# A change to a kernel

A Trainium2 kernel in raw Bass. Each change is traced through the code before it is run; then its result is given, and at the end why.

## The inputs

From the reference program:

~~~python
kernel_name = 'mk_cond_resid_d1_seqx_r2_3a38c0'
_drawn_inputs = setup_inputs
def setup_inputs(seed: int=0):
    np.random.seed(seed)
    _w = jnp.asarray
    def _rec_inputs():
        import jax
        import jax.numpy as jnp
        _rk = jax.random.key(seed)
        x = -0.0003929 + 0.9999 * jax.random.normal(jax.random.fold_in(_rk, 1), (8, 1024, 512), jnp.float32)
        _lenS = 1024 - jax.random.randint(jax.random.fold_in(_rk, 7), (8,), 0, max(1, 1024 // 4) + 1, jnp.int32)
        _lenS2 = 1024 - jax.random.randint(jax.random.fold_in(_rk, 8), (8,), 0, max(1, 1024 // 4) + 1, jnp.int32)
        itok_BxS_2_50255 = jax.random.randint(jax.random.fold_in(_rk, 11), (8, 1024), 2, 25128, jnp.int32)
        cond_1024 = -0.00920427 + 1.00102 * jax.random.normal(jax.random.fold_in(_rk, 12), (8, 512), jnp.float32)
        return (x, itok_BxS_2_50255, cond_1024)
    x, itok_BxS_2_50255, cond_1024 = _rec_inputs()
    def _L0_cond_setup():
        import jax, jax.numpy as jnp
        import numpy as np
        HASH_PRIME = 5099
        MIN_CAPACITY = 4
        key = jax.random.key(seed)
        ks = jax.random.split(key, 8)
        B, T, D, F, E = (8, 1024, 512, 1024, 16)
        return {'x': jax.random.normal(ks[0], (B, T, D), dtype=jnp.float32), 'token_ids': jax.random.randint(ks[1], (B, T), 0, 50257, dtype=jnp.int32), 'shift_state': jax.random.normal(ks[2], (B, D), dtype=jnp.float32), 'time_maa_k': jax.random.uniform(ks[3], (D,), dtype=jnp.float32), 'time_maa_r': jax.random.uniform(ks[4], (D,), dtype=jnp.float32), 'w_recept': jax.random.normal(ks[5], (D, D), dtype=jnp.float32) * 0.02, 'w_key': jax.random.normal(ks[6], (E, D, F), dtype=jnp.float32) * 0.02, 'w_value': jax.random.normal(ks[7], (E, F, D), dtype=jnp.float32) * 0.02}
    _L0_cond_all = _L0_cond_setup()
    _L0_cond_in = {k: v for k, v in _L0_cond_all.items() if k in ('time_maa_k', 'time_maa_r', 'w_recept', 'w_key', 'w_value')}
    del _L0_cond_all
    return {'x': x, 'itok_BxS_2_50255': itok_BxS_2_50255, 'cond_1024': cond_1024, 'L0_cond_time_maa_k': _L0_cond_in['time_maa_k'], 'L0_cond_time_maa_r': _L0_cond_in['time_maa_r'], 'L0_cond_w_recept': _L0_cond_in['w_recept'], 'L0_cond_w_key': _L0_cond_in['w_key'], 'L0_cond_w_value': _L0_cond_in['w_value']}
def setup_inputs(seed=0):
    import zlib
    import numpy as np
    out = dict(_drawn_inputs(seed))
    spreads = {}
    factors = {'cond_1024': 8.0, 'L0_cond_time_maa_r': 8.0, 'L0_cond_w_recept': 6.101}
    for name, (base, spread) in spreads.items():
        noise = np.random.default_rng([zlib.crc32(name.encode()), seed]).standard_normal(out[name].shape)
        drawn = base * np.exp(spread * noise) if base else spread * noise
        out[name] = jnp.asarray(drawn.astype(out[name].dtype))
    for name, factor in factors.items():
        out[name] = (out[name] * factor).astype(out[name].dtype)
    return out
~~~

## The kernel

This version passes the check below. Parts that the changes do not touch are left out, as marked.

~~~python
import math
from contextlib import ExitStack
import concourse.bass as bass
from concourse import mybir
F32 = mybir.dt.float32
F32R = mybir.dt.float32r
BF16 = mybir.dt.bfloat16
I32 = mybir.dt.int32
ALU = mybir.AluOpType
ACT = mybir.ActivationFunctionType
AX_X = mybir.AxisListType.X
HASH_PRIME = 5099
P = 128
RAW_SLOTS = 3
H_SLOTS = 3
X_SLOTS = 3
BLOCK = 32
MIX_SLOTS = 5
JB = 2
def moe_token_shift(nc, x, pairs, xs_t, ids, maa_k, maa_r, w_recept_t, w_key, w_value, out, gates):
    B, T = ids.shape
    E, D, F = w_key.shape
    N = B * T
    C = N // E
    J = N // P
    ST = C // P
    A = N // P
    G = N // C
    Q = P // BLOCK
    DQ = D // Q
    SB = C // BLOCK
    GB = T // C
    JG = J // JB
    KD, KF = D // P, F // P
    assert E & (E - 1) == 0 and E * C == N and T & (T - 1) == 0 and T % J == 0 and T % C == 0
    assert D == 512 and F == 2 * D and ST == KD == Q == 4 and KF == 8 and G == 16
    assert DQ == KD * BLOCK
    unhash = pow(HASH_PRIME, -1, E)
    CHUNK = F
    FPC = CHUNK // D
    NCH = KD + KF // FPC
    N_CONST = 8
    PE_COUNT, PE_DROP, PE_INVERT, PE_SPREAD = 12, 22, 41, 44
    DVE_ROUTE = (6, 8, 14, 16, 18, 19, 24, 25, 26, 28, 29, 30, 32, 33, 34, 36, 37, 42, 45)
    HALF = C // 2
    WARM = 8
    SIG_AFTER = [g * KD + min(5 + g, 2 * KD - 1) for g in range(G)]
    FIRST_XK = (60, 61, 62, 63)
    FIRST_KEY = (46, 49, 52, 55)
    with ExitStack() as ctx:
        def sb(name, shape, dt):
            return ctx.enter_context(nc.sbuf_tensor(name, shape, dt))
        def psum(name):
            return ctx.enter_context(nc.psum_tensor(name, [P, 512], F32))
        def sem(name):
            return ctx.enter_context(nc.semaphore(name))
        ident = sb("ident", [P, P], F32)
        maar = sb("maar", [P, KD], F32)
        keep_r = sb("keep_r", [P, KD], F32)
        maak = sb("maak", [P, KD], F32)
        sigmoid_table = sb("sigmoid_table", [P, 1], F32)
        mask = sb("mask", [P, A], F32)
        row_tok = sb("row_tok", [P, A], I32)
        row_pair = sb("row_pair", [P, E * SB], I32)
        raw = sb("raw", [P, RAW_SLOTS, CHUNK], F32)
        gate = sb("gate", [P, ST, D], F32)
        phase1_words = []
        with ExitStack() as phase1:
            def p1(name, shape, dt=F32):
                phase1_words.append(math.prod(shape[1:]))
                return phase1.enter_context(nc.sbuf_tensor(name, shape, dt))
# ... lines 72 to 75 left out
            mix = p1("mix", [P, MIX_SLOTS, C])
            xr_hi = p1("xr_hi", [P, 2, KD, C], F32R)
            xr_lo = p1("xr_lo", [P, 2, KD, C], F32R)
        pair_odd = sb("pair_odd", [P, SB, 2 * DQ], F32)
        wv_hi = sb("wv_hi", [P, KF, D], F32R)
        wv_lo = sb("wv_lo", [P, KF, D], F32R)
        hid = sb("hid", [P, H_SLOTS, C], F32)
        h_hi = sb("h_hi", [P, KF, C], F32R)
        h_lo = sb("h_lo", [P, KF, C], F32R)
        sb("phase1_rest", [P, sum(phase1_words) - 4 * KF * C - H_SLOTS * C - SB * 2 * DQ], F32)
        with ExitStack() as routing:
            def rt(name, shape, dt=F32):
                return routing.enter_context(nc.sbuf_tensor(name, shape, dt))
# ... lines 89 to 96 left out
            totals = rt("totals", [P, E], BF16)
            drop_total = rt("drop_total", [P, 1], BF16)
            index_b = rt("index_b", [P, P, JB], BF16)
            index_j = rt("index_j", [P, J], BF16)
            oh_b = rt("oh_b", [P, JG, P, JB], BF16)
            oh_a = rt("oh_a", [P, JG, A, JB], BF16)
            oh_aw = rt("oh_aw", [P, JG, 2, A, JB], BF16)
            b_b = rt("b_b", [P, J], BF16)
            a_b = rt("a_b", [P, J], BF16)
            wide = {name: rt(name, [P, J], dt) for name, dt in (
                ("id_i", I32), ("id_low", I32), ("id_low_b", BF16), ("e_i", I32), ("e_f", F32),
                ("slot_keep", F32), ("within", F32), ("keep", F32), ("drop", F32), ("drop_cum", F32),
                ("drop_rank", F32), ("slot_drop", F32), ("slot_diff", F32), ("slot_i", I32),
# ... lines 110 to 113 left out
            empty = rt("empty", [P, E])
            empty_incl = rt("empty_incl", [P, E])
            empty_excl = rt("empty_excl", [P, E])
            lane = rt("lane", [P, 1])
            slot_pos = rt("slot_pos", [P, ST])
            select = rt("select", [P, Q, Q, BLOCK])
            lane_i = rt("lane_i", [P, 1], I32)
            quarter_i = rt("quarter_i", [P, 1], I32)
            quarter = rt("quarter", [P, 1])
            tok_j = rt("tok_j", [P, A])
            tok_f = rt("tok_f", [P, A])
            zeros = rt("zeros", [P, P + C], BF16)
        id_i = wide["id_i"][:, :]
        wk_hi = sb("wk_hi", [P, KD, F], F32R)
        wk_lo = sb("wk_lo", [P, KD, F], F32R)
        xrow = sb("xrow", [P, ST, D], F32)
        pair_even = sb("pair_even", [P, SB, 2 * DQ], F32)
        prev_t = sb("prev_t", [P, 2, C], F32)
        cur_t = sb("cur_t", [P, 2, C], F32)
        xk_hi = sb("xk_hi", [P, KD, C], F32R)
        xk_lo = sb("xk_lo", [P, KD, C], F32R)
        pair = [pair_even, pair_odd]
        group_gate = [gate, wr_raw]
        acc = [psum(f"acc{i}") for i in range(4)]
        rt_bank = psum("rt_bank")
        count_ps = rt_bank[:, 0:2 * E]
        drop_ps = rt_bank[:, 2 * E:2 * E + 1]
        inv_ps = rt_bank[:, P:P + 2 * A]
        tok_ps = rt_bank[:, 2 * P:2 * P + Q * A]
        s_ids = sem("s_ids")
        s_maak = sem("s_maak")
        s_wrec = [sem(f"s_wrec{k}") for k in range(KD)]
# ... lines 146 to 156 left out
        s_xg = [sem(f"s_xg{b}") for b in range(X_SLOTS)]
        s_store = [sem(f"s_store{b}") for b in range(2)]
        s_cur = [sem(f"s_cur{t}") for t in range(ST)]
        s_pair = [sem(f"s_pair{b}") for b in range(2)]
        s_gat = [sem(f"s_gat{t}") for t in range(ST)]
        s_scat = [sem(f"s_scat{t}") for t in range(ST)]
        s_zero = sem("s_zero")
        s_ident = sem("s_ident")
        s_table = sem("s_table")
        s_const = sem("s_const")
        s_index = sem("s_index")
        s_route = sem("s_route")
        s_totals = sem("s_totals")
        s_drops = sem("s_drops")
        s_count = sem("s_count")
        s_oh = sem("s_oh")
        s_inv = sem("s_inv")
        s_tok = sem("s_tok")
        s_spread = sem("s_spread")
        s_rows = sem("s_rows")
        s_wrhi = sem("s_wrhi")
        s_wrlo = sem("s_wrlo")
        s_hi_right = sem("s_hi_right")
        s_mix = sem("s_mix")
# ... lines 181 to 186 left out
        s_block = sem("s_block")
# ... lines 188 to 201 left out
        def _(sp):
            def load_group(g, k):
                first = g * C + g // GB
                rows = slice(k * P, (k + 1) * P)
                if g == 0 and k == 0:
                    sp.dma_start(xT[:, 0, 0, 1 + HALF:1 + C], xs_t[rows, 1 + HALF:1 + C]).then_inc(
                        s_x[0][0], 16)
                else:
                    sp.dma_start(xT[:, g % X_SLOTS, k, :],
                                 xs_t[rows, first:first + 1 + C]).then_inc(s_x[g % X_SLOTS][k], 16)
            def load_whole_group(g):
                sp.wait_ge(s_mix, KD * (g - X_SLOTS + 1))
                first = g * C + g // GB
                sp.dma_start(xT[:, g % X_SLOTS, :, :],
                             xs_t[:, first:first + 1 + C].rearrange("(k p) n -> p k n", p=P)).then_inc(
                                 s_xg[g % X_SLOTS], 16)
            def store_gates(g):
                sp.wait_ge(s_sig, (g + 1) * ST)
                sp.dma_start(gates[g * C:(g + 1) * C, :].rearrange("(t p) d -> p t d", p=P),
                             group_gate[g % 2][:, :, :]).then_inc(s_store[g % 2], 16)
            key = w_key.rearrange("e (k p) f -> e k p f", p=P)
            value = w_value.rearrange("e (c i p) d -> e c p i d", p=P, i=FPC)
            def load_weight(n):
                e, c = divmod(n, NCH)
                if n >= RAW_SLOTS:
                    sp.wait_ge(s_wlo, n - RAW_SLOTS + 1)
                slot = raw[:, n % RAW_SLOTS, :]
                if c < KD:
                    sp.dma_start(slot, key[e, c]).then_inc(s_raw[n % RAW_SLOTS], 16)
                else:
                    sp.dma_start(slot.rearrange("p (i d) -> p i d", i=FPC),
                                 value[e, c - KD]).then_inc(s_raw[n % RAW_SLOTS], 16)
            def load_w_recept(k):
                sp.dma_start(wr_raw[:, k, :], w_recept_t[k * P:(k + 1) * P, :]).then_inc(s_wrec[k], 16)
            sp.dma_start(xT[:, 0, 0, 0:1 + HALF], xs_t[0:P, 0:1 + HALF]).then_inc(s_x_left, 16)
            load_w_recept(0)
            load_group(0, 0)
            for k in range(1, KD):
                load_group(0, k)
                load_w_recept(k)
            for k in range(KD):
                load_group(1, k)
            sp.dma_start(id_i, ids.rearrange("b (q j) -> (b q) j", j=J)).then_inc(s_ids, 16)
            sp.dma_start(maak[:, :], maa_k[:, :]).then_inc(s_maak, 16)
            for k in range(KD):
                load_group(2, k)
            for g in range(G):
                if g == 3:
                    for n in range(RAW_SLOTS):
                        load_weight(n)
                if g + X_SLOTS < G:
                    load_whole_group(g + X_SLOTS)
                for c in range(KD):
                    if FIRST_KEY[c] // KD == g:
                        load_weight(RAW_SLOTS + c)
                store_gates(g)
            for n in range(RAW_SLOTS + KD, E * NCH):
                load_weight(n)
        @block.gpsimd
        def _(pool):
            small_ints = {"allow_small_or_imprecise_dtypes": True}
            pool.memset(ident[:, :], 0.0).then_inc(s_zero, 1)
            pool.wait_ge(s_zero, 1)
            pool.affine_select(out=ident[:, :], in_=ident[:, :], compare_op=ALU.not_equal, fill=1.0,
                               base=0, pattern=[[-1, P]], channel_multiplier=1).then_inc(s_ident, 1)
            pool.iota(residue[:, :], [[unhash, E]], base=0, channel_multiplier=0).then_inc(s_table, 1)
            pool.wait_ge(s_maar, 16)
            pool.tensor_scalar(keep_r[:, :], maar[:, :], -1.0, 1.0, ALU.mult, ALU.add).then_inc(s_keep, 1)
            pool.wait_ge(s_mix_left, 1)
            pool.tensor_copy(xr_hi[:, 0, 0, 0:HALF], mix[:, 0, 0:HALF]).then_inc(s_hi_left, 1)
            pool.wait_ge(s_mix, 1)
            pool.tensor_copy(xr_hi[:, 0, 0, HALF:C], mix[:, 0, HALF:C]).then_inc(s_hi_right, 1)
            pool.memset(segment[:, :, :], 1.0).then_inc(s_zero, 1)
            pool.wait_ge(s_zero, 2)
            pool.memset(segment[:, :, 0:1], 0.0).then_inc(s_table, 1)
            pool.memset(tri[:, :], 1.0).then_inc(s_zero, 1)
            pool.memset(ones[:, :], 1.0).then_inc(s_const, 1)
            pool.wait_ge(s_zero, 3)
            pool.affine_select(out=tri[:, :], in_=tri[:, :], compare_op=ALU.is_gt, fill=0.0,
                               base=0, pattern=[[1, P]], channel_multiplier=-1).then_inc(s_const, 1)
            pool.iota(slot_base[:, :], [[C, E]], base=-1, channel_multiplier=0,
                      **small_ints).then_inc(s_const, 1)
            pool.memset(wide["ones_j"][:, :], 1.0).then_inc(s_const, 1)
            pool.iota(lane[:, :], [[0, 1]], base=0, channel_multiplier=1,
                      **small_ints).then_inc(s_const, 1)
            pool.iota(lane_i[:, :], [[0, 1]], base=0, channel_multiplier=1).then_inc(s_const, 1)
            pool.iota(slot_pos[:, :], [[P, ST]], base=0, channel_multiplier=1,
                      **small_ints).then_inc(s_const, 1)
            pool.iota(index_j[:, :], [[1, J]], base=0, channel_multiplier=0,
                      **small_ints).then_inc(s_const, 1)
            pool.iota(index_b[:, :, :], [[1, P], [0, JB]], base=0, channel_multiplier=0,
                      **small_ints).then_inc(s_index, 1)
            def gather(table, e, t, rows, dst, s):
                a = e * ST + t
                pool.indirect_dma_start(dst, None, table,
                                        bass.IndirectOffsetOnAxis(rows[:, a:a + 1], 0)).then_inc(s, 16)
            def gather_cur(e, t):
                if e > 0:
                    pool.wait_ge(s_scat[t], 16 * e)
                gather(x, e, t, row_tok, xrow[:, t, :], s_cur[t])
            def gather_gate(e, t):
                if e > 0:
                    pool.wait_ge(s_res, (e - 1) * ST + t + 1)
                gather(gates, e, t, row_tok, gate[:, t, :], s_gat[t])
            def gather_pairs(e):
                if e >= 2:
                    pool.wait_ge(s_block, 2 * KD * (e - 1))
                for i in range(SB):
                    a = e * SB + i
                    pool.indirect_dma_start(pair[e % 2][:, i, :], None, pairs,
                                            bass.IndirectOffsetOnAxis(row_pair[:, a:a + 1], 0)).then_inc(
                                                s_pair[e % 2], 16)
            def scatter(e, t):
                a = e * ST + t
                pool.wait_ge(s_res, e * ST + t + 1)
                pool.indirect_dma_start(out, bass.IndirectOffsetOnAxis(row_tok[:, a:a + 1], 0),
                                        xrow[:, t, :], None).then_inc(s_scat[t], 16)
            pool.wait_ge(s_rows, 1)
            gather_pairs(0)
            for t in range(ST):
                gather_cur(0, t)
            pool.wait_ge(s_mix, G * KD)
            gather_pairs(1)
            for b in range(2):
                pool.wait_ge(s_store[b], 16 * (G // 2))
            for t in range(ST):
                gather_gate(0, t)
            for e in range(E):
                if e + 2 < E:
                    gather_pairs(e + 2)
                for t in range(ST):
                    scatter(e, t)
                    if e + 1 < E:
# ... lines 335 to 343 left out
        def weight_dst(n, key, value):
            c = n % NCH
            return key[:, c, :] if c < KD else value[:, (c - KD) * FPC:(c - KD + 1) * FPC, :].rearrange(
                "p i d -> p (i d)")
        @block.scalar
        def _(act):
# ... lines 350 to 362 left out
            def split_xr(n):
                g, k = divmod(n, KD)
                act.wait_ge(s_mix, n + 1)
                if g >= 2:
                    act.wait_ge(s_R, ST * (g - 1))
                act.copy(xr_hi[:, g % 2, k, :], mix[:, n % MIX_SLOTS, :]).then_inc(s_rhi, 1)
            def sigmoids(g):
                for t in range(ST):
                    act.wait_ge(s_R, g * ST + t + 1)
                    if g == 1 and t == 0:
                        act.wait_ge(s_wrlo, KD)
                    if g > 1:
                        act.wait_ge(s_store[g % 2], 16 * (g // 2))
                    act.activation(group_gate[g % 2][:, t, :], acc[t][:, :], ACT.Sigmoid).then_inc(s_sig, 1)
            def split_weight(n):
                e, c = divmod(n, NCH)
                act.wait_ge(s_raw[n % RAW_SLOTS], 16 * (n // RAW_SLOTS + 1))
                if n == 0:
                    act.wait_ge(s_rows, 1)
                if e > 0 and c == 0:
                    act.wait_ge(s_U, KF * e)
                if n == KD:
                    act.wait_ge(s_store[1], 16 * (G // 2))
                if e > 0 and c == KD:
                    act.wait_ge(s_D, ST * e)
                act.copy(weight_dst(n, wk_hi, wv_hi), raw[:, n % RAW_SLOTS, :]).then_inc(s_whi, 1)
            def split_xk(e, k):
                act.wait_ge(s_xk, e * KD + k + 1)
                if e > 0:
                    act.wait_ge(s_U, KF * e)
                act.copy(xk_hi[:, k, :], prev_t[:, k % 2, :]).then_inc(s_xhi, 1)
            def relu(n):
                act.wait_ge(s_U, n + 1)
                if n >= H_SLOTS:
                    act.wait_ge(s_hlo, n - H_SLOTS + 1)
                act.activation(hid[:, n % H_SLOTS, :], acc[n % 4][:, :], ACT.Relu).then_inc(s_relu, 1)
            def split_hidden(n):
                act.wait_ge(s_sq, n + 1)
                act.copy(h_hi[:, n % KF, :], hid[:, n % H_SLOTS, :]).then_inc(s_hhi, 1)
            def split_w_recept(k):
                act.wait_ge(s_wrec[k], 16)
                act.copy(wr_hi[:, k, :], wr_raw[:, k, :]).then_inc(s_wrhi, 1)
# ... lines 405 to 444 left out
        def _(dve):
            steps = [0]
            v = {name: t[:, :] for name, t in wide.items()}
            def step(ins, read_next=True):
                steps[0] += 1
                ins.then_inc(s_route, 1)
                if read_next:
                    dve.wait_ge(s_route, steps[0])
            def over_j(w):
                return w[:, :].unsqueeze(2).to_broadcast([P, w.shape[1], J])
            def over(w, n):
                return w.unsqueeze(1).to_broadcast([P, n, w.shape[1]])
            def by_group(w, n):
                return w.rearrange("p (g i) -> p g i", i=JB).unsqueeze(2).to_broadcast(
                    [P, w.shape[1] // JB, n, JB])
            def each_group(w, n):
                return w.unsqueeze(1).to_broadcast([P, n, w.shape[1], JB])
            def by_slots(w):
                return w[:, :, :].rearrange("p e j -> p j e")
            def routing():
# ... lines 465 to 473 left out
                dve.wait_ge(s_table, 2)
                dve.wait_ge(s_const, N_CONST)
                step(dve.tensor_tensor_scan(cum[:, :, :].rearrange("p e j -> p (e j)"),
                                            segment[:, :, :].rearrange("p e j -> p (e j)"),
# ... lines 478 to 526 left out
                for q in range(4):
                    js = slice(q * J // 4, (q + 1) * J // 4)
                    gs = slice(q * JG // 4, (q + 1) * JG // 4)
                    step(dve.tensor_tensor(oh_b[:, gs, :, :], by_group(b_b[:, js], P),
                                           each_group(index_b[:, :, :], JG // 4), ALU.is_equal), q == 3)
                    yield
                step(dve.tensor_tensor(oh_a[:, :, :, :], by_group(a_b[:, :], A),
                                       each_group(index_b[:, 0:A, :], JG), ALU.is_equal))
                yield
                step(dve.tensor_scalar(oh_aw[:, :, 0, :, :], oh_a[:, :, :, :], lane[:, 0:1], None,
                                       ALU.mult), False)
                yield
                dve.tensor_tensor(oh_aw[:, :, 1, :, :], oh_a[:, :, :, :], by_group(index_j[:, :], A),
                                  ALU.mult).then_inc(s_oh, 1)
                step(dve.tensor_tensor(mask[:, :].rearrange("p (e t) -> p e t", t=ST),
                                       slot_pos[:, :].unsqueeze(1).to_broadcast([P, E, ST]),
                                       filled[:, :].unsqueeze(2).to_broadcast([P, E, ST]), ALU.is_lt),
                     False)
                yield
                dve.wait_ge(s_ident, 1)
                step(dve.tensor_copy(select[:, :, :, :],
                                     ident[:, :].rearrange("p (b r) -> p b r", b=Q).unsqueeze(2)
                                     .to_broadcast([P, Q, Q, BLOCK])), False)
                dve.wait_ge(s_inv, 1)
                step(dve.tensor_copy(tok_j[:, :], inv_ps[:, A:2 * A]))
                dve.scalar_tensor_tensor(tok_f[:, :], inv_ps[:, 0:A], float(J), tok_j[:, :],
                                         ALU.mult, ALU.add).then_inc(s_tok, 1)
                dve.wait_ge(s_tok, 1)
                step(dve.tensor_copy(row_tok[:, :], tok_f[:, :]))
                step(dve.tensor_scalar(quarter_i[:, :], lane_i[:, :], BLOCK.bit_length() - 1, None,
                                       ALU.logical_shift_right))
                step(dve.tensor_copy(quarter[:, :], quarter_i[:, :]))
                yield
                dve.wait_ge(s_spread, 1)
                dve.tensor_scalar(row_pair[:, :].rearrange("p (a b) -> p b a", b=Q),
                                  tok_ps[:, :].rearrange("p (b a) -> p b a", b=Q), float(Q),
                                  quarter[:, 0:1], ALU.mult, ALU.add).then_inc(s_rows, 1)
                yield
            def mix_left():
                slot = mix[:, 0, 0:HALF]
                before, here = xT[:, 0, 0, 0:HALF], xT[:, 0, 0, 1:1 + HALF]
                factor = maar[:, 0:1]
                dve.wait_ge(s_x_left, 16)
                dve.tensor_tensor(slot, before, here, ALU.subtract).then_inc(s_left, 1)
                dve.wait_ge(s_left, 1)
                dve.wait_ge(s_maar, 16)
                dve.scalar_tensor_tensor(slot, slot, factor, here, ALU.mult, ALU.add).then_inc(s_mix_left, 1)
            def split_left():
                dve.wait_ge(s_hi_left, 1)
                dve.tensor_tensor(xr_lo[:, 0, 0, 0:HALF], mix[:, 0, 0:HALF],
                                  xr_hi[:, 0, 0, 0:HALF].bitcast(F32), ALU.subtract).then_inc(s_lo_left, 1)
            def mix_xr(n):
                g, k = divmod(n, KD)
                first = HALF if n == 0 else 0
                slot = mix[:, n % MIX_SLOTS, first:C]
                dve.wait_ge(s_term, n + 1)
                dve.scalar_tensor_tensor(slot, xT[:, g % X_SLOTS, k, first:C], maar[:, k:k + 1],
                                         slot, ALU.mult, ALU.add).then_inc(s_mix, 1)
            def split_xr(n):
                g, k = divmod(n, KD)
                first = HALF if n == 0 else 0
                if n == 0:
                    dve.wait_ge(s_hi_right, 1)
                else:
                    dve.wait_ge(s_rhi, n)
                dve.tensor_tensor(xr_lo[:, g % 2, k, first:C], mix[:, n % MIX_SLOTS, first:C],
                                  xr_hi[:, g % 2, k, first:C].bitcast(F32),
                                  ALU.subtract).then_inc(s_rlo, 1)
            def split_weight(n):
                dve.wait_ge(s_whi, n + 1)
                dve.tensor_tensor(weight_dst(n, wk_lo, wv_lo), raw[:, n % RAW_SLOTS, :],
                                  weight_dst(n, wk_hi, wv_hi).bitcast(F32), ALU.subtract).then_inc(s_wlo, 1)
            def mix_xk(e, c):
                n = e * KD + c
                prev, cur = prev_t[:, c % 2, :], cur_t[:, c % 2, :]
                if c == 0:
                    dve.wait_ge(s_pair[e % 2], 16 * SB * (e // 2 + 1))
                if n >= 2:
                    dve.wait_ge(s_xlo, n - 1)
                for half, dst in enumerate((prev, cur)):
                    first = half * DQ + c * BLOCK
                    dve.transpose(dst.rearrange("p (s r) -> p s r", r=BLOCK),
                                  pair[e % 2][:, :, first:first + BLOCK]).then_inc(s_block, 1)
                dve.wait_ge(s_block, 2 * n + 2)
                dve.tensor_tensor(prev, prev, cur, ALU.subtract).then_inc(s_xdiff, 1)
                dve.wait_ge(s_xdiff, n + 1)
                dve.scalar_tensor_tensor(prev, prev, maak[:, c:c + 1], cur,
                                         ALU.mult, ALU.add).then_inc(s_xk, 1)
            def split_xk(e, k):
                dve.wait_ge(s_xhi, e * KD + k + 1)
                dve.tensor_tensor(xk_lo[:, k, :], prev_t[:, k % 2, :], xk_hi[:, k, :].bitcast(F32),
                                  ALU.subtract).then_inc(s_xlo, 1)
            def square(n):
                dve.wait_ge(s_relu, n + 1)
                h = hid[:, n % H_SLOTS, :]
                dve.tensor_tensor(h, h, h, ALU.mult).then_inc(s_sq, 1)
            def split_hidden(n):
                dve.wait_ge(s_hhi, n + 1)
                dve.tensor_tensor(h_lo[:, n % KF, :], hid[:, n % H_SLOTS, :],
                                  h_hi[:, n % KF, :].bitcast(F32), ALU.subtract).then_inc(s_hlo, 1)
            def result(e, t):
                n = e * ST + t
                dve.wait_ge(s_D, n + 1)
                dve.wait_ge(s_gat[t], 16 * (e + 1))
                dve.wait_ge(s_cur[t], 16 * (e + 1))
                dve.scalar_tensor_tensor(gate[:, t, :], acc[t][:, :], mask[:, n:n + 1], gate[:, t, :],
                                         ALU.mult, ALU.mult).then_inc(s_y, 1)
                dve.wait_ge(s_y, n + 1)
                dve.tensor_tensor(xrow[:, t, :], gate[:, t, :], xrow[:, t, :], ALU.add).then_inc(s_res, 1)
            def split_w_recept(k):
                dve.wait_ge(s_wrhi, k + 1)
                dve.tensor_tensor(wr_lo[:, k, :], wr_raw[:, k, :], wr_hi[:, k, :].bitcast(F32),
                                  ALU.subtract).then_inc(s_wrlo, 1)
# ... lines 640 to 708 left out
        def _(pe):
            def triple(bank, hi, lo, m_hi, m_lo, first, last):
                pe.matmul(bank[:, :], hi, m_hi, start=first, stop=False)
                pe.matmul(bank[:, :], hi, m_lo, start=False, stop=False)
                return pe.matmul(bank[:, :], lo, m_hi, start=False, stop=last)
            def warm():
                pe.wait_ge(s_zeros, 1)
                for i in range(WARM):
                    pe.matmul(rt_bank[:, :], zeros[:, 0:P], zeros[:, P:P + C], start=True, stop=True)
            def first_pass(k, tiles, stationary, moving, first=False):
                for t in tiles:
                    pe.matmul(acc[t][:, :], stationary[:, 0, k, t * P:(t + 1) * P], moving[:, k, :],
                              start=first, stop=False)
# ... lines 722 to 735 left out
            def receptance_passes(k):
                pe.wait_ge(s_wrhi, k + 1)
                pe.wait_ge(s_rhi, k)
                first_pass(k, range(ST), xr_hi, wr_hi)
                pe.wait_ge(s_rlo, k + 1)
                first_pass(k, range(ST), xr_lo, wr_hi)
                pe.wait_ge(s_wrlo, k + 1)
                first_pass(k, range(ST), xr_hi, wr_lo)
            def receptance(g, k):
                pe.wait_ge(s_rlo, g * KD + k + 1)
                if g == 0:
                    pe.wait_ge(s_wrlo, k + 1)
                for t in range(ST):
                    if g > 0 and k == 0:
                        pe.wait_ge(s_sig, (g - 1) * ST + t + 1)
                    rows = slice(t * P, (t + 1) * P)
                    mm = triple(acc[t], xr_hi[:, g % 2, k, rows], xr_lo[:, g % 2, k, rows],
                                wr_hi[:, k, :], wr_lo[:, k, :], k == 0, k == KD - 1)
                    if k == KD - 1:
                        mm.then_inc(s_R, 1)
            def count():
                pe.wait_ge(s_totals, 1)
                pe.matmul(count_ps[:, 0:E], tri[:, :], totals[:, :], start=True, stop=True)
                pe.matmul(count_ps[:, E:2 * E], ones[:, :], totals[:, :], start=True,
                          stop=True).then_inc(s_count, 1)
            def count_drops():
                pe.wait_ge(s_drops, 1)
                pe.matmul(drop_ps[:, 0:1], tri[:, :], drop_total[:, :], start=True,
                          stop=True).then_inc(s_count, 1)
            def invert():
                pe.wait_ge(s_oh, 1)
                for j in range(J):
                    jg, i = divmod(j, JB)
                    mm = pe.matmul(inv_ps[:, 0:2 * A], oh_b[:, jg, :, i],
                                   oh_aw[:, jg, :, :, i].rearrange("p h a -> p (h a)"),
                                   start=(j == 0), stop=(j == J - 1))
                mm.then_inc(s_inv, 1)
            def spread():
                pe.wait_ge(s_tok, 1)
                for b in range(Q):
                    mm = pe.matmul(tok_ps[:, b * A:(b + 1) * A],
                                   select[:, b, :, :].rearrange("p q r -> p (q r)"), tok_f[:, :],
                                   start=True, stop=True)
                mm.then_inc(s_spread, 1)
            def up(e, m):
                n = e * KF + m
                if m >= 4:
                    pe.wait_ge(s_relu, n - 3)
                elif e == 0:
                    pe.wait_ge(s_sig, (G - 1) * ST + m + 1)
                else:
                    pe.wait_ge(s_y, (e - 1) * ST + m + 1)
                cols = slice(m * P, (m + 1) * P)
                for k in range(KD):
                    if m == 0:
                        pe.wait_ge(s_wlo, e * NCH + k + 1)
                        pe.wait_ge(s_xlo, e * KD + k + 1)
                    mm = triple(acc[m % 4], wk_hi[:, k, cols], wk_lo[:, k, cols], xk_hi[:, k, :],
                                xk_lo[:, k, :], k == 0, k == KD - 1)
                mm.then_inc(s_U, 1)
            def down(e, t):
                pe.wait_ge(s_relu, e * KF + 5 + t)
                rows = slice(t * P, (t + 1) * P)
                for k in range(KF):
                    if t == 0:
                        if k % FPC == 0:
                            pe.wait_ge(s_wlo, e * NCH + KD + k // FPC + 1)
                        pe.wait_ge(s_hlo, e * KF + k + 1)
                    mm = triple(acc[t], h_hi[:, k, rows], h_lo[:, k, rows], wv_hi[:, k, :], wv_lo[:, k, :],
                                k == 0, k == KF - 1)
                mm.then_inc(s_D, 1)
            warm()
            for g in range(G):
                for k in range(KD):
                    if g == 0 and k == 0:
                        receptance_left()
                    elif g == 0 and k < KD - 1:
                        receptance_passes(k)
                    else:
                        receptance(g, k)
                    for part, at in ((count, PE_COUNT), (count_drops, PE_DROP),
                                     (invert, PE_INVERT), (spread, PE_SPREAD)):
                        if g * KD + k == at:
                            part()
            for e in range(E):
# ... lines 821 to 824 left out
def kernel(**inputs):
# ... lines 826 to 832 left out
    B, T, D = x.shape
    E, _, F = w_key.shape
    xs = _np.concatenate([cond[:, None, :], x], axis=1)
    q, c, r = P // BLOCK, D // P, BLOCK
    arrays = {
        "x": _np.ascontiguousarray(x).reshape(B * T, D),
        "pairs": _np.stack([xs[:, :-1].reshape(B, T, q, D // q), x.reshape(B, T, q, D // q)],
                           axis=3).reshape(B * T * q, 2 * D // q),
        "xs_t": _np.ascontiguousarray(xs.reshape(B * (T + 1), D).T),
        "token_ids": _np.ascontiguousarray(inputs["itok_BxS_2_50255"]),
        "time_maa_k": _np.ascontiguousarray(
            _np.asarray(inputs["L0_cond_time_maa_k"]).reshape(q, c, r).transpose(0, 2, 1)).reshape(P, c),
        "time_maa_r": _np.ascontiguousarray(
            _np.asarray(inputs["L0_cond_time_maa_r"]).reshape(c, P).T),
# ... lines 847 to 852 left out
    args = [nc.dram_tensor(name, a.shape, _mybir.dt.from_np(a.dtype), kind="ExternalInput").ap()
            for name, a in arrays.items()]
    out = nc.dram_tensor("out", (B * T, D), _mybir.dt.float32, kind="ExternalOutput").ap()
    gates = nc.dram_tensor("gates", (B * T, D), _mybir.dt.float32, kind="Internal").ap()
# ... lines 857 to 860 left out
~~~

## The check

Each version is built for the chip and then run in the instruction-level simulator with its race detector on. The run must end, and the outputs must be finite and agree with the reference within bounds. A version can fail by a data race, a semaphore race, a deadlock, NaN or inf, wrong values, a read of memory that it has not written, or a refusal by the build. The simulator fills memory that was never written with NaN and refuses most reads of bytes that still belong to an earlier tile. The race detector takes semaphore waits and drains, with what follows from them, as order. Queue order serves between TensorE's matmuls and transposes, except in the row-tile case below; on another engine it does not order a compute instruction's write after an earlier compute instruction's read, whatever the distance. It also counts as data races, when nothing orders them, two engines on one PSUM bank and 32-partition quadrant, reads included; two matmuls from different row tiles of one tiling mode into one bank and quadrant; and two Pool instructions in which different Q7 cores both read or both write the same 16 partitions, the cores being counted from each operand's start partition. A wait on an engine's compute instruction covers its earlier compute instructions. Most reads of SBUF or PSUM bytes last written under another tensor's name are refused, padding included.

## Change 1, to the kernel above

~~~diff
--- before.py
+++ after.py
@@ -39,13 +39,17 @@
     CHUNK = F
     FPC = CHUNK // D
     NCH = KD + KF // FPC
-    N_CONST = 8
-    PE_COUNT, PE_DROP, PE_INVERT, PE_SPREAD = 12, 22, 41, 44
-    DVE_ROUTE = (6, 8, 14, 16, 18, 19, 24, 25, 26, 28, 29, 30, 32, 33, 34, 36, 37, 42, 45)
+    N_CONST = 6
+    EXP_BASE = 63
+    TOKEN_SHIFT = 23 - (J.bit_length() - 1)
+    TOKEN_BASE = EXP_BASE * J
+    PE_COUNT, PE_DROP, PE_INVERT = 12, 22, 40
+    DVE_ROUTE = (6, 8, 14, 16, 18, 19, 24, 25, 26, 28, 29, 30, 32, 33, 34, 36, 41)
     HALF = C // 2
     WARM = 8
     SIG_AFTER = [g * KD + min(5 + g, 2 * KD - 1) for g in range(G)]
     FIRST_XK = (60, 61, 62, 63)
+    LAY_OUT_FIRST = 12
     FIRST_KEY = (46, 49, 52, 55)
     with ExitStack() as ctx:
         def sb(name, shape, dt):
@@ -54,14 +58,12 @@
             return ctx.enter_context(nc.psum_tensor(name, [P, 512], F32))
         def sem(name):
             return ctx.enter_context(nc.semaphore(name))
-        ident = sb("ident", [P, P], F32)
         maar = sb("maar", [P, KD], F32)
         keep_r = sb("keep_r", [P, KD], F32)
         maak = sb("maak", [P, KD], F32)
         sigmoid_table = sb("sigmoid_table", [P, 1], F32)
         mask = sb("mask", [P, A], F32)
         row_tok = sb("row_tok", [P, A], I32)
-        row_pair = sb("row_pair", [P, E * SB], I32)
         raw = sb("raw", [P, RAW_SLOTS, CHUNK], F32)
         gate = sb("gate", [P, ST, D], F32)
         phase1_words = []
@@ -76,7 +78,7 @@
             mix = p1("mix", [P, MIX_SLOTS, C])
             xr_hi = p1("xr_hi", [P, 2, KD, C], F32R)
             xr_lo = p1("xr_lo", [P, 2, KD, C], F32R)
-        pair_odd = sb("pair_odd", [P, SB, 2 * DQ], F32)
+        rows_next = sb("rows_next", [P, ST, 2 * D], F32)
         wv_hi = sb("wv_hi", [P, KF, D], F32R)
         wv_lo = sb("wv_lo", [P, KF, D], F32R)
         hid = sb("hid", [P, H_SLOTS, C], F32)
@@ -97,10 +99,11 @@
             totals = rt("totals", [P, E], BF16)
             drop_total = rt("drop_total", [P, 1], BF16)
             index_b = rt("index_b", [P, P, JB], BF16)
-            index_j = rt("index_j", [P, J], BF16)
+            token_bits = rt("token_bits", [P, J], I32)
+            token_b = rt("token_b", [P, J], BF16)
             oh_b = rt("oh_b", [P, JG, P, JB], BF16)
             oh_a = rt("oh_a", [P, JG, A, JB], BF16)
-            oh_aw = rt("oh_aw", [P, JG, 2, A, JB], BF16)
+            oh_aw = rt("oh_aw", [P, JG, A, JB], BF16)
             b_b = rt("b_b", [P, J], BF16)
             a_b = rt("a_b", [P, J], BF16)
             wide = {name: rt(name, [P, J], dt) for name, dt in (
@@ -114,32 +117,28 @@
             empty = rt("empty", [P, E])
             empty_incl = rt("empty_incl", [P, E])
             empty_excl = rt("empty_excl", [P, E])
-            lane = rt("lane", [P, 1])
             slot_pos = rt("slot_pos", [P, ST])
-            select = rt("select", [P, Q, Q, BLOCK])
-            lane_i = rt("lane_i", [P, 1], I32)
-            quarter_i = rt("quarter_i", [P, 1], I32)
-            quarter = rt("quarter", [P, 1])
-            tok_j = rt("tok_j", [P, A])
-            tok_f = rt("tok_f", [P, A])
+            tok_i = rt("tok_i", [P, A], I32)
             zeros = rt("zeros", [P, P + C], BF16)
         id_i = wide["id_i"][:, :]
         wk_hi = sb("wk_hi", [P, KD, F], F32R)
         wk_lo = sb("wk_lo", [P, KD, F], F32R)
         xrow = sb("xrow", [P, ST, D], F32)
-        pair_even = sb("pair_even", [P, SB, 2 * DQ], F32)
+        pair = sb("pair", [P, SB, 2 * DQ], F32)
         prev_t = sb("prev_t", [P, 2, C], F32)
         cur_t = sb("cur_t", [P, 2, C], F32)
+        with ExitStack() as first:
+            rows_first = first.enter_context(nc.sbuf_tensor("rows_first", [P, ST, 2 * D], F32))
         xk_hi = sb("xk_hi", [P, KD, C], F32R)
         xk_lo = sb("xk_lo", [P, KD, C], F32R)
-        pair = [pair_even, pair_odd]
+        def token_rows(e):
+            return rows_first if e == 0 else rows_next
         group_gate = [gate, wr_raw]
         acc = [psum(f"acc{i}") for i in range(4)]
         rt_bank = psum("rt_bank")
         count_ps = rt_bank[:, 0:2 * E]
         drop_ps = rt_bank[:, 2 * E:2 * E + 1]
-        inv_ps = rt_bank[:, P:P + 2 * A]
-        tok_ps = rt_bank[:, 2 * P:2 * P + Q * A]
+        inv_ps = rt_bank[:, P:P + A]
         s_ids = sem("s_ids")
         s_maak = sem("s_maak")
         s_wrec = [sem(f"s_wrec{k}") for k in range(KD)]
@@ -157,11 +156,11 @@
         s_xg = [sem(f"s_xg{b}") for b in range(X_SLOTS)]
         s_store = [sem(f"s_store{b}") for b in range(2)]
         s_cur = [sem(f"s_cur{t}") for t in range(ST)]
-        s_pair = [sem(f"s_pair{b}") for b in range(2)]
+        s_fetch = [sem(f"s_fetch{t}") for t in range(ST)]
+        s_pair = sem("s_pair")
         s_gat = [sem(f"s_gat{t}") for t in range(ST)]
         s_scat = [sem(f"s_scat{t}") for t in range(ST)]
         s_zero = sem("s_zero")
-        s_ident = sem("s_ident")
         s_table = sem("s_table")
         s_const = sem("s_const")
         s_index = sem("s_index")
@@ -171,8 +170,6 @@
         s_count = sem("s_count")
         s_oh = sem("s_oh")
         s_inv = sem("s_inv")
-        s_tok = sem("s_tok")
-        s_spread = sem("s_spread")
         s_rows = sem("s_rows")
         s_wrhi = sem("s_wrhi")
         s_wrlo = sem("s_wrlo")
@@ -233,6 +230,15 @@
                                  value[e, c - KD]).then_inc(s_raw[n % RAW_SLOTS], 16)
             def load_w_recept(k):
                 sp.dma_start(wr_raw[:, k, :], w_recept_t[k * P:(k + 1) * P, :]).then_inc(s_wrec[k], 16)
+            def lay_out(e):
+                if e > 0:
+                    sp.wait_ge(s_block, 2 * KD * e)
+                for t in range(ST):
+                    sp.wait_ge(s_fetch[t], 16 * (e + 1))
+                    for q in range(Q):
+                        sp.dma_start(pair[q * BLOCK:(q + 1) * BLOCK, t * Q:(t + 1) * Q, :],
+                                     token_rows(e)[:, t, q * 2 * DQ:(q + 1) * 2 * DQ].rearrange(
+                                         "(b r) c -> r b c", r=BLOCK)).then_inc(s_pair, 16)
             sp.dma_start(xT[:, 0, 0, 0:1 + HALF], xs_t[0:P, 0:1 + HALF]).then_inc(s_x_left, 16)
             load_w_recept(0)
             load_group(0, 0)
@@ -254,16 +260,18 @@
                 for c in range(KD):
                     if FIRST_KEY[c] // KD == g:
                         load_weight(RAW_SLOTS + c)
+                if g == LAY_OUT_FIRST:
+                    lay_out(0)
                 store_gates(g)
+            lay_out(1)
             for n in range(RAW_SLOTS + KD, E * NCH):
+                if n % NCH == RAW_SLOTS + 2 and n > NCH:
+                    if n // NCH + 1 < E:
+                        lay_out(n // NCH + 1)
                 load_weight(n)
         @block.gpsimd
         def _(pool):
             small_ints = {"allow_small_or_imprecise_dtypes": True}
-            pool.memset(ident[:, :], 0.0).then_inc(s_zero, 1)
-            pool.wait_ge(s_zero, 1)
-            pool.affine_select(out=ident[:, :], in_=ident[:, :], compare_op=ALU.not_equal, fill=1.0,
-                               base=0, pattern=[[-1, P]], channel_multiplier=1).then_inc(s_ident, 1)
             pool.iota(residue[:, :], [[unhash, E]], base=0, channel_multiplier=0).then_inc(s_table, 1)
             pool.wait_ge(s_maar, 16)
             pool.tensor_scalar(keep_r[:, :], maar[:, :], -1.0, 1.0, ALU.mult, ALU.add).then_inc(s_keep, 1)
@@ -272,23 +280,20 @@
             pool.wait_ge(s_mix, 1)
             pool.tensor_copy(xr_hi[:, 0, 0, HALF:C], mix[:, 0, HALF:C]).then_inc(s_hi_right, 1)
             pool.memset(segment[:, :, :], 1.0).then_inc(s_zero, 1)
-            pool.wait_ge(s_zero, 2)
+            pool.wait_ge(s_zero, 1)
             pool.memset(segment[:, :, 0:1], 0.0).then_inc(s_table, 1)
             pool.memset(tri[:, :], 1.0).then_inc(s_zero, 1)
             pool.memset(ones[:, :], 1.0).then_inc(s_const, 1)
-            pool.wait_ge(s_zero, 3)
+            pool.wait_ge(s_zero, 2)
             pool.affine_select(out=tri[:, :], in_=tri[:, :], compare_op=ALU.is_gt, fill=0.0,
                                base=0, pattern=[[1, P]], channel_multiplier=-1).then_inc(s_const, 1)
             pool.iota(slot_base[:, :], [[C, E]], base=-1, channel_multiplier=0,
                       **small_ints).then_inc(s_const, 1)
             pool.memset(wide["ones_j"][:, :], 1.0).then_inc(s_const, 1)
-            pool.iota(lane[:, :], [[0, 1]], base=0, channel_multiplier=1,
-                      **small_ints).then_inc(s_const, 1)
-            pool.iota(lane_i[:, :], [[0, 1]], base=0, channel_multiplier=1).then_inc(s_const, 1)
             pool.iota(slot_pos[:, :], [[P, ST]], base=0, channel_multiplier=1,
                       **small_ints).then_inc(s_const, 1)
-            pool.iota(index_j[:, :], [[1, J]], base=0, channel_multiplier=0,
-                      **small_ints).then_inc(s_const, 1)
+            pool.iota(token_bits[:, :], [[1, J]], base=TOKEN_BASE,
+                      channel_multiplier=J).then_inc(s_const, 1)
             pool.iota(index_b[:, :, :], [[1, P], [0, JB]], base=0, channel_multiplier=0,
                       **small_ints).then_inc(s_index, 1)
             def gather(table, e, t, rows, dst, s):
@@ -303,32 +308,30 @@
                 if e > 0:
                     pool.wait_ge(s_res, (e - 1) * ST + t + 1)
                 gather(gates, e, t, row_tok, gate[:, t, :], s_gat[t])
-            def gather_pairs(e):
-                if e >= 2:
-                    pool.wait_ge(s_block, 2 * KD * (e - 1))
-                for i in range(SB):
-                    a = e * SB + i
-                    pool.indirect_dma_start(pair[e % 2][:, i, :], None, pairs,
-                                            bass.IndirectOffsetOnAxis(row_pair[:, a:a + 1], 0)).then_inc(
-                                                s_pair[e % 2], 16)
+            def gather_rows(e):
+                if e == 1:
+                    pool.wait_ge(s_mix, G * KD)
+                elif e > 1:
+                    pool.wait_ge(s_pair, 16 * SB * e)
+                for t in range(ST):
+                    gather(pairs, e, t, row_tok, token_rows(e)[:, t, :], s_fetch[t])
             def scatter(e, t):
                 a = e * ST + t
                 pool.wait_ge(s_res, e * ST + t + 1)
                 pool.indirect_dma_start(out, bass.IndirectOffsetOnAxis(row_tok[:, a:a + 1], 0),
                                         xrow[:, t, :], None).then_inc(s_scat[t], 16)
             pool.wait_ge(s_rows, 1)
-            gather_pairs(0)
+            gather_rows(0)
             for t in range(ST):
                 gather_cur(0, t)
-            pool.wait_ge(s_mix, G * KD)
-            gather_pairs(1)
+            gather_rows(1)
             for b in range(2):
                 pool.wait_ge(s_store[b], 16 * (G // 2))
             for t in range(ST):
                 gather_gate(0, t)
             for e in range(E):
                 if e + 2 < E:
-                    gather_pairs(e + 2)
+                    gather_rows(e + 2)
                 for t in range(ST):
                     scatter(e, t)
                     if e + 1 < E:
@@ -533,34 +536,20 @@
                 step(dve.tensor_tensor(oh_a[:, :, :, :], by_group(a_b[:, :], A),
                                        each_group(index_b[:, 0:A, :], JG), ALU.is_equal))
                 yield
-                step(dve.tensor_scalar(oh_aw[:, :, 0, :, :], oh_a[:, :, :, :], lane[:, 0:1], None,
-                                       ALU.mult), False)
-                yield
-                dve.tensor_tensor(oh_aw[:, :, 1, :, :], oh_a[:, :, :, :], by_group(index_j[:, :], A),
+                step(dve.tensor_scalar(token_bits[:, :], token_bits[:, :], TOKEN_SHIFT, None,
+                                       ALU.logical_shift_left))
+                step(dve.tensor_copy(token_b[:, :], token_bits[:, :].bitcast(F32)))
+                dve.tensor_tensor(oh_aw[:, :, :, :], oh_a[:, :, :, :], by_group(token_b[:, :], A),
                                   ALU.mult).then_inc(s_oh, 1)
                 step(dve.tensor_tensor(mask[:, :].rearrange("p (e t) -> p e t", t=ST),
                                        slot_pos[:, :].unsqueeze(1).to_broadcast([P, E, ST]),
                                        filled[:, :].unsqueeze(2).to_broadcast([P, E, ST]), ALU.is_lt),
                      False)
                 yield
-                dve.wait_ge(s_ident, 1)
-                step(dve.tensor_copy(select[:, :, :, :],
-                                     ident[:, :].rearrange("p (b r) -> p b r", b=Q).unsqueeze(2)
-                                     .to_broadcast([P, Q, Q, BLOCK])), False)
                 dve.wait_ge(s_inv, 1)
-                step(dve.tensor_copy(tok_j[:, :], inv_ps[:, A:2 * A]))
-                dve.scalar_tensor_tensor(tok_f[:, :], inv_ps[:, 0:A], float(J), tok_j[:, :],
-                                         ALU.mult, ALU.add).then_inc(s_tok, 1)
-                dve.wait_ge(s_tok, 1)
-                step(dve.tensor_copy(row_tok[:, :], tok_f[:, :]))
-                step(dve.tensor_scalar(quarter_i[:, :], lane_i[:, :], BLOCK.bit_length() - 1, None,
+                step(dve.tensor_scalar(tok_i[:, :], inv_ps[:, :].bitcast(I32), TOKEN_SHIFT, None,
                                        ALU.logical_shift_right))
-                step(dve.tensor_copy(quarter[:, :], quarter_i[:, :]))
-                yield
-                dve.wait_ge(s_spread, 1)
-                dve.tensor_scalar(row_pair[:, :].rearrange("p (a b) -> p b a", b=Q),
-                                  tok_ps[:, :].rearrange("p (b a) -> p b a", b=Q), float(Q),
-                                  quarter[:, 0:1], ALU.mult, ALU.add).then_inc(s_rows, 1)
+                dve.tensor_scalar(row_tok[:, :], tok_i[:, :], -TOKEN_BASE, None, ALU.add).then_inc(s_rows, 1)
                 yield
             def mix_left():
                 slot = mix[:, 0, 0:HALF]
@@ -600,13 +589,13 @@
                 n = e * KD + c
                 prev, cur = prev_t[:, c % 2, :], cur_t[:, c % 2, :]
                 if c == 0:
-                    dve.wait_ge(s_pair[e % 2], 16 * SB * (e // 2 + 1))
+                    dve.wait_ge(s_pair, 16 * SB * (e + 1))
                 if n >= 2:
                     dve.wait_ge(s_xlo, n - 1)
                 for half, dst in enumerate((prev, cur)):
                     first = half * DQ + c * BLOCK
                     dve.transpose(dst.rearrange("p (s r) -> p s r", r=BLOCK),
-                                  pair[e % 2][:, :, first:first + BLOCK]).then_inc(s_block, 1)
+                                  pair[:, :, first:first + BLOCK]).then_inc(s_block, 1)
                 dve.wait_ge(s_block, 2 * n + 2)
                 dve.tensor_tensor(prev, prev, cur, ALU.subtract).then_inc(s_xdiff, 1)
                 dve.wait_ge(s_xdiff, n + 1)
@@ -766,17 +755,9 @@
                 pe.wait_ge(s_oh, 1)
                 for j in range(J):
                     jg, i = divmod(j, JB)
-                    mm = pe.matmul(inv_ps[:, 0:2 * A], oh_b[:, jg, :, i],
-                                   oh_aw[:, jg, :, :, i].rearrange("p h a -> p (h a)"),
+                    mm = pe.matmul(inv_ps[:, :], oh_b[:, jg, :, i], oh_aw[:, jg, :, i],
                                    start=(j == 0), stop=(j == J - 1))
                 mm.then_inc(s_inv, 1)
-            def spread():
-                pe.wait_ge(s_tok, 1)
-                for b in range(Q):
-                    mm = pe.matmul(tok_ps[:, b * A:(b + 1) * A],
-                                   select[:, b, :, :].rearrange("p q r -> p (q r)"), tok_f[:, :],
-                                   start=True, stop=True)
-                mm.then_inc(s_spread, 1)
             def up(e, m):
                 n = e * KF + m
                 if m >= 4:
@@ -814,7 +795,7 @@
                     else:
                         receptance(g, k)
                     for part, at in ((count, PE_COUNT), (count_drops, PE_DROP),
-                                     (invert, PE_INVERT), (spread, PE_SPREAD)):
+                                     (invert, PE_INVERT)):
                         if g * KD + k == at:
                             part()
             for e in range(E):
@@ -837,7 +818,7 @@
     arrays = {
         "x": _np.ascontiguousarray(x).reshape(B * T, D),
         "pairs": _np.stack([xs[:, :-1].reshape(B, T, q, D // q), x.reshape(B, T, q, D // q)],
-                           axis=3).reshape(B * T * q, 2 * D // q),
+                           axis=3).reshape(B * T, 2 * D),
         "xs_t": _np.ascontiguousarray(xs.reshape(B * (T + 1), D).T),
         "token_ids": _np.ascontiguousarray(inputs["itok_BxS_2_50255"]),
         "time_maa_k": _np.ascontiguousarray(
~~~

### Trace

1. Hunks in order.
- Constants: `N_CONST` 8→6, `TOKEN_SHIFT`, `TOKEN_BASE`, `PE_INVERT` 40, `DVE_ROUTE` 19→17 entries, `LAY_OUT_FIRST = 12`.
- Tensors: `ident`, `row_pair`, `select`, `lane` and `tok_f` go. `rows_next`, `rows_first`, `token_bits`, `token_b` and `tok_i` come. `pair` becomes one buffer, and `inv_ps` is 64 columns.
- Semaphores: `s_fetch[t]` and a single `s_pair` come; `s_ident`, `s_tok` and `s_spread` go.
- SP: `lay_out(e)` copies `token_rows(e)` into `pair`, called at g=12, after the gates, and inside the weight loop.
- Pool: fewer constants; `gather_rows` replaces `gather_pairs`.
- DVE: tokens travel as float bit patterns; `mix_xk` reads `pair`.
- PE: `invert` is narrower and `spread` goes. Host: `pairs` becomes (B*T, 2*D).

2. Numbers: N=8192, C=512, J=A=64, ST=Q=4, DQ=128, SB=16, G=16, KD=4, NCH=8. `TOKEN_SHIFT` = 23-6 = 17 and `TOKEN_BASE` = 4032.

3. Does the encoding hold? `token_bits` is 4032+64p+j; the largest value is 12223, and 12223·2^17 is about 1.60e9, below 2^31. As fp32 the exponent field is 63+p (63 to 190) and the top six mantissa bits are j. BF16 keeps seven, so `token_b` is exact and finite. A one-hot product adds one such value and zeros in fp32. Shifting right by 17 returns 4032+token, and the fp32 add of -4032 is exact below 2^24. The Trainium skill's scalar-operand page says shifts act on raw bits. Values survive.

4. Are the routing reads ordered? `step(...)` waits after the shift and again after the copy, before `oh_aw` reads `token_b`. `invert` waits `s_oh`; DVE waits `s_inv` before reading the bank; `tok_i` is stepped before `row_tok`. The moving operand `oh_aw[:, jg, :, i]` is [128, 64], matching `inv_ps`. One VectorE input is in PSUM, read as I32, and the output is SBUF.

5. Do the counts agree? `s_const` increments: `ones`, `tri`, `slot_base`, `ones_j`, `slot_pos`, `token_bits`, which is 6. `s_zero` reaches 1 at `segment` and 2 at `tri`, as waited. Two yields left the printed tail, and two entries left `DVE_ROUTE`. `invert` follows n=40 and its consumer sits at 41, the same distance as 41 and 42 before.

6. Space: `rows_next` is 4·1024 words, equal to the old `pair_odd`, so `phase1_rest` still balances. `rows_first` is 16 KiB over `xk_hi` and `xk_lo` at 8 KiB each. Routing loses more than it gains. `rows_first` is first written after `s_rows`, when the routing readers have ended. `xk_hi` is written after `s_xk`, which follows the full `s_pair`, so the `rows_first` reads are complete.

7. Is `pair` reused safely? `lay_out(e)` waits `s_block >= 8e`, so all eight transposes of each earlier expert are done. It issues 4·4 = 16 DMAs, 256 increments, and `mix_xk` waits 256(e+1): 256, 512, and last 4096. `gather_rows(2)` waits 512, after `lay_out(1)` has read `rows_next`. `gather_rows(15)` waits 3840. Only full totals are waited for.

8. Can `s_fetch[t]` mix experts 0 and 1? SP waits 16 for e=0. `gather_rows(1)` waits only `s_mix >= 64`. If `mix_xr(63)` follows `mix_xk(0, 0)` on DVE, it follows `s_pair >= 256` and hence SP's waits. `FIRST_XK` begins at 60, but the DVE loop is left out, so the exact order is not visible. Later rounds are closed by `s_pair`. This remains unsettled and carries little weight.

9. Does the new chain stall? `lay_out(0)` at g=12 follows `load_whole_group(15)`, so the mix inputs are already issued. It needs `s_rows`, produced about n=41. `lay_out(1)` needs `s_block` 8 from the first `mix_xk` set and rows from Pool, which needs `s_mix` 64. Store 12, needed by `sigmoids(14)`, follows only the fetch waits. `lay_out(2)` sits at n=13 and needs transposes of expert 1, while Pool's `gather_rows(2)` at e=0 needs `lay_out(1)`. No cycle shows in the printed lines.

10. Is the layout the intended one? A `pairs` row holds columns q·256 + half·128 + d. The transposes want `pair[q*32+r, t*4+b, :]` from token row b·32+r. The intended mapping is right for q=0 and q=3 alike.

11. Is the source operand of `lay_out` legal for a DMA? It is `token_rows(e)[:, t, q * 2 * DQ:(q + 1) * 2 * DQ].rearrange("(b r) c -> r b c", r=BLOCK)`. Partitions split into b (4) and r (32). The result's dims are r: one partition, count 32; b: 32 partitions, count 4; c: one element, count 256. The second dim therefore steps whole partitions on the SBUF side. The destination is ordinary: 32 partitions, 4 slots, 256 words.

12. The Trainium skill's DMA page describes this form, `(k p) f -> p k f`: it builds and runs, but the DGE takes the partition from dim 0 only and applies later steps inside that partition's row. The exempt case is a destination walked through a shape register, and this is a source. For t=0, q=0, b=0 the read is partitions 0 to 31, correctly. For b=1 the step is 32 rows of 4096 words, 131072 words or 512 KiB along the same partition. The SBUF page gives 224 KiB active, so b=1, 2 and 3 leave the partition. All 16 copies per expert do this, beginning with `lay_out(0)`. No semaphore touches it.

13. If an execution model read the pattern flat, as partition times row plus element, step 10's mapping would hold and the version could pass. On the chip's rule, three quarters of `pair` comes from outside the tensor.

14. Weighing: routing, counts, space and `pair` reuse close. The `s_fetch` order rests on an unseen DVE loop. The partition-stepping source of `lay_out` is certain on every schedule and is met first, in `lay_out(0)`. Its stated address for b=1 lies outside the partition, so the forecast is an out-of-bounds or foreign read, with real doubt over how the simulator treats the pattern.

Verdict before the run: it reads memory that it has not written, or goes out of bounds (chance of passing: 42 in 100).

### Result

The version was refused by the build.

~~~text
AssertionError: Cannot rearrange SBTensorHandle or PSumTensorHandle across different partitions
  line 838, in kernel: moe_token_shift(nc, *args, out, gates)
  line 198, in moe_token_shift: @block.sync
  line 264, in _: lay_out(0)
  line 240, in lay_out: token_rows(e)[:, t, q * 2 * DQ:(q + 1) * 2 * DQ].rearrange(
~~~

## Trying a fix

Step 11 names the fault: line 240's rearrange in `lay_out(0)` splits 128 partitions into `b` and `r`, and the build refuses it "across different partitions". The repair slices each `b` directly; one copy per (q, b) covering every `t` keeps sixteen copies and `s_pair`'s 256.

~~~diff
--- before.py
+++ after.py
@@ -236,8 +236,10 @@
                 for t in range(ST):
                     sp.wait_ge(s_fetch[t], 16 * (e + 1))
-                    for q in range(Q):
-                        sp.dma_start(pair[q * BLOCK:(q + 1) * BLOCK, t * Q:(t + 1) * Q, :],
-                                     token_rows(e)[:, t, q * 2 * DQ:(q + 1) * 2 * DQ].rearrange(
-                                         "(b r) c -> r b c", r=BLOCK)).then_inc(s_pair, 16)
+                for q in range(Q):
+                    quarter = pair[q * BLOCK:(q + 1) * BLOCK, :, :].rearrange("p (t b) c -> p t b c", b=Q)
+                    for b in range(Q):
+                        sp.dma_start(quarter[:, :, b, :],
+                                     token_rows(e)[b * BLOCK:(b + 1) * BLOCK, :,
+                                                   q * 2 * DQ:(q + 1) * 2 * DQ]).then_inc(s_pair, 16)
             sp.dma_start(xT[:, 0, 0, 0:1 + HALF], xs_t[0:P, 0:1 + HALF]).then_inc(s_x_left, 16)
             load_w_recept(0)
~~~

Both sides become 32 partitions by 4 slots by 256 words, with partitions only in dim 0; slot `t * Q + b` still receives token block `b`. Sixteen copies keep every `s_pair` count, and all four `s_fetch` waits precede them. The refusal hid the unsettled order of `gather_rows(1)` after SP's wait for 16, which rests on the left-out DVE loop; another build refusal is less likely. Chance of passing: 72 in 100.

The patched version failed with a semaphore race.

~~~text
SemaphoreRace: Pool (I-766) increments semaphore 139:s_fetch0 from 16 to 32 and is not ordered after SP (I-130)'s wait for it >= 16, which can be met by Pool (I-741) (incremented it to 16) and also by this update: on hardware the wait may pass after either.
~~~

### A second try, on top of the first

The first fault is gone: the version builds, and a second one that the refusal hid now shows, the order that step 8 left open. SP's wait on `s_fetch0` for 16 is the one in `lay_out(0)`. Pool's first update of it, to 16, comes from `gather_rows(0)`; the second, 16 to 32, from `gather_rows(1)`, which waits only for `s_mix` at `G * KD`. Nothing there orders it after SP's wait or after the first gather has landed, so the second gather's partial increments could fill the count. For e > 1 the wait for `s_pair` at `16 * SB * e` closes this; change 1 left e = 1 out. The repair must extend it to e = 1: 256 arrives only after SP's four waits, so all four `s_fetch` semaphores are covered.

~~~diff
--- before.py
+++ after.py
@@ -314,5 +314,5 @@
                 if e == 1:
                     pool.wait_ge(s_mix, G * KD)
-                elif e > 1:
+                if e > 0:
                     pool.wait_ge(s_pair, 16 * SB * e)
                 for t in range(ST):
~~~

`gather_rows(1)` now follows all sixteen copies of `lay_out(0)`, hence SP's waits, for every t. The `s_mix` wait stays, protecting the bytes under `rows_next`. `lay_out(0)` needs only `gather_rows(0)`, already issued by Pool, and the SP work before it asks nothing of later Pool work, so no cycle appears. No count or space changes. What remains is a later fault, in values or in the left-out DVE order, that this race hid. Chance of passing: 82 in 100.

The patched version passed the check.

The check confirms both patches together: the first alone got past the build, and the second closed the reported race. It cures the fault for the check; the version was not run on a chip. Given up: each copy now waits for all four gathers of its expert, and expert 1's row gathers for the whole first layout. The second try's "must" is too strong: a wait by Pool on each `s_fetch[t]` for 16 before `gather_rows(1)` would put the new increments after the counted ones, which is enough for this race. No later expert needs mending: `gather_rows(e)` already waited on `s_pair` for e > 1.

## Why change 1 failed

The builder's rule decides the refusal: in raw Bass an SBUF or PSUM tensor may not have its partition axis rearranged into another dimension. The DMA page of the Trainium skill gives a reason for such a rule. Before the change the indirect gathers filled `pair[e % 2][:, i, :]` with the partition axis whole.

For the second fault the rule concerns a wait for at least a count: an increment that it did not count is safe if ordered after the wait, or after the increments that it counted. The old `s_pair[e % 2]` kept experts 0 and 1 on separate semaphores; `s_fetch[t]` joined them.

On a chip. The build refuses this version, so no program exists and nothing reaches a chip.

The trace in hindsight. Steps 11 and 12 found the operand and the rule, but step 12 took "builds and runs" as covering this call. That passage speaks of an access pattern; whether the `rearrange` on an SBUF slice would be accepted was not asked. Steps 13 and 14 then weighed only how the pattern would be read, and the forecast of a bad read in step 14 was wrong: the build stopped before any copy could run. The other printed rearranges on SBUF tensors keep `p` first and whole, while those that split rows, such as `"(k p) n -> p k n"`, act on DRAM. That contrast pointed to a refusal by the build.

Step 8 asked the right question about `s_fetch[t]` but gave it little weight. The run after the first try showed that the wait on `s_mix` does not bring the order that step 8 hoped for. The printed contrast was in `gather_rows`: a wait on `s_pair` for e > 1 and none for e = 1.

To carry over. When a change to a raw Bass kernel adds a `rearrange` on an SBUF or PSUM tensor, check that the partition axis stays first and unsplit; there a pattern that moves part of it into a later dimension is refused by the builder, whereas the same pattern on a DRAM tensor is allowed. When rounds share a semaphore, check that each round's increments, the second round's included, come after the previous round's wait or after the increments that it counted.
